# A change to a kernel

A Trainium2 kernel in raw Bass. Each change is traced through the code before it is run; then its result is given, and at the end why.

## The inputs

The reference program's inputs, by name, type and shape:

~~~text
x: float32 [4, 512, 512]
ctx_1024: float32 [4, 512, 256]
g_xattn: float32 [2]
g_ffn: float32 [2]
L0_xattn_in_proj_w: float32 [512, 256]
L0_xattn_conv_w: float32 [512, 4]
L0_xattn_conv_b: float32 [512]
L0_xattn_x_proj_w: float32 [48, 512]
L0_xattn_dt_proj_w: float32 [512, 16]
L0_xattn_dt_proj_b: float32 [512]
L0_xattn_A_log: float32 [512, 16]
L0_xattn_D: float32 [512]
L0_ffn_gate_weight: float32 [16, 512]
L0_ffn_expert_bias: float32 [16]
L0_ffn_gate_proj: float32 [16, 256, 512]
L0_ffn_up_proj: float32 [16, 256, 512]
L0_ffn_down_proj: float32 [16, 512, 256]
L0_ffn_shared_gate: float32 [256, 512]
L0_ffn_shared_up: float32 [256, 512]
L0_ffn_shared_down: float32 [512, 256]
L1_xattn_in_proj_w: float32 [512, 256]
L1_xattn_conv_w: float32 [512, 1, 4]
L1_xattn_conv_b: float32 [512]
L1_xattn_x_proj_w: float32 [48, 512]
L1_xattn_dt_proj_w: float32 [512, 16]
L1_xattn_dt_proj_b: float32 [512]
L1_xattn_A_log: float32 [512, 16]
L1_xattn_D: float32 [512]
L1_ffn_base_w: float32 [512, 512]
L1_ffn_base_b: float32 [512]
L1_ffn_router_w: float32 [8, 512]
L1_ffn_router_b: float32 [8]
L1_ffn_lora_A: float32 [8, 512, 16]
L1_ffn_lora_B: float32 [8, 16, 512]
~~~

## The kernel

This version passes the check below. Parts that the changes do not touch are left out, as marked.

~~~python
from contextlib import ExitStack
import concourse.bass as bass
from concourse import mybir
F32 = mybir.dt.float32
I32 = mybir.dt.int32
U32 = mybir.dt.uint32
ALU = mybir.AluOpType
ACT = mybir.ActivationFunctionType
AX = mybir.AxisListType
P = 128
NB, L, D = 4, 512, 512
DM, NS, DR, DC = 256, 16, 16, 4
ET, QT, KC = D // P, L // P, DM // P
NT = NB * QT
NE, TOPK, NGRP, GKEEP, SCALING = 16, 4, 4, 2, 2.5
GSZ = NE // NGRP
INNER = 256
IT = INNER // P
TILE = 256
RT = TILE // P
CHUNKS = (NB * L * TOPK + NE * (P - 1)) // P
FULL, HALF = 32, 15
NTILE = FULL + HALF
WGU = ET * INNER
WPK = 2 * WGU + IT * D
E1, RANK1, LSCALE = 8, 16, 2.0
MR = E1 * RANK1 + E1
EPS = 1e-5
# ... lines 29 to 39 left out
BLOCKS = [1 if k else RT for k in KINDS]
DONE = [sum(BLOCKS[:j]) for j in range(NTILE + 1)]
NCH = RT * FULL + HALF
PAIRS = TOPK * NT
PPR = 8
# ... lines 45 to 48 left out
def build(nc, t):
    with ExitStack() as ctx:
        def sb(name, shape, dt=F32):
            return ctx.enter_context(nc.sbuf_tensor(name, shape, dt))
        def sem(name):
            return ctx.enter_context(nc.semaphore(name))
        X = sb("x_res", [P, NT, D])
        Y = sb("y_scan", [P, NB, ET, L])
        DEL = sb("delta", [P, 2, ET, L])
        DU = sb("du", [P, 2, ET, L])
        DA = sb("decay", [P, 2, 2, L])
        W = sb("state", [P, 4, 2, L])
        BC = sb("bc_rows", [P, 4, 2, L])
        SW = sb("softplus_tmp", [P, ET, L])
        ZS = sb("z_gate", [P, QT, D])
        YSB = sb("expert_out", [P, RT, D])
        HB = sb("hidden", [P, 2, 2 * TILE])
        MW = sb("expert_w", [P, 2, WPK])
        CTX = sb("ctx_t", [P, KC, L])
        INW = sb("in_w", [P, KC, D])
        XPW = sb("xproj_w", [P, 2, ET, DR + 2 * NS])
        DTW = sb("dt_w", [DR + 2 * NS, D])
        CH = sb("chan", [P, 2, ET, CHC])
        AN = sb("neg_a", [P, 2, ET, NS])
        XDBL = sb("x_dbl", [DR + 2 * NS, L])
        ID = sb("ident", [P, P])
# ... lines 75 to 81 left out
        MV = sb("mean_var", [P, QT, 2])
        RS = sb("rstd", [P, QT])
        NBI = sb("neg_mean_rstd", [P, QT])
        RK = sb("rank", [P, NT, NE])
        CW = sb("route_w", [P, NT, NE])
        SEL = sb("selected", [P, NT, NE])
        SM = sb("small", [P, 8, QT * NE])
        SLU = sb("slots", [P, TOPK, NT], U32)
        CWK = sb("slot_w", [P, TOPK, NT])
        TE = sb("tile_expert", [P, NTILE], I32)
        def flat(ap):
            return ap.rearrange("p a b -> p (a b)")
        ST = SM[:, 7, 0:QT * 6].rearrange("p (q s) -> p q s", s=6)
        XN, XNT = Y[:, 2], Y[:, 3]
        T1, T2 = flat(ZS[:, 0:2]), flat(ZS[:, 2:4])
        IDX = SEL[:, :, :].rearrange("p t e -> p (t e)")[:, 0:NCH].bitcast(I32)
        FREE = MW[:, 1, 4 * L:]
        COUNT1 = FREE[:, 0:P]
        ROWID, NROWID, NROW1 = FREE[:, P:P + NT], FREE[:, P + NT:P + 2 * NT], FREE[:, P + 2 * NT:P + 2 * NT + PAIRS]
        CHUNK1 = SM[:, 5, 0:PAIRS]
        TAPS = [flat(YSB[:, :, :])[:, i * P:(i + 1) * P] for i in range(RT * D // P)]
        TAPS += [FREE[:, 2 * P + i * P:3 * P + i * P] for i in range(ET * (DC - 1) - len(TAPS))]
        ROWHOT = [v.rearrange("p (c r) -> p c r", r=P) for v in (flat(XN[:, 0:2]), flat(XN[:, 2:4]), T1)]
        CHUNKHOT = [v.rearrange("p (t k j) -> p t k j", k=TOPK, j=NCH) for v in (
# ... lines 106 to 114 stand in the diff
        BB = SW[:, 0, :]
        DAS = [DA[:, 0], DA[:, 1]] + [
            MW[:, 1, a * 2 * L:(a + 1) * 2 * L].rearrange("p (m n) -> p m n", m=2) for a in range(2)]
        XN1, XNT1 = [DEL[:, 0], DEL[:, 1]], [DU[:, 0], DU[:, 1]]
        MID, MIDT = BC[:, 0, 0:1].rearrange("p a (q n) -> p (a q) n", q=QT), BC[:, 1, 0]
# ... lines 120 to 123 left out
        MIDL = [bank[:, 0:2 * MR].rearrange("p (q m) -> p q m", m=MR) for bank in (PRE[0], AUX[0])]
        XT = PS[:, 0:2].rearrange("p a (k r) -> p a k r", k=ET // 2)
        bc_d = nc.dram_tensor("bc_d", (STAGES, 2 * NS, L), F32, kind="Internal").ap()
        xn_d = nc.dram_tensor("xn_d", (NB * L, D), F32, kind="Internal").ap()
        ys_d = nc.dram_tensor("ys_d", (NCH * P, D), F32, kind="Internal").ap()
        ys_c = ys_d.rearrange("(c p) n -> p c n", p=P)
# ... lines 130 to 132 left out
        ld_chan, ld_proj, ld_small, ld_shared = sem("ld_chan"), sem("ld_proj"), sem("ld_small"), sem("ld_shared")
        ld_x = [sem(f"ld_x{b}") for b in range(NB)]
        ld_inw, ld_dtw, ld_ffn1 = sem("ld_inw"), sem("ld_dtw"), sem("ld_ffn1")
        ctx_in, bc_stored = sem("ctx_in"), sem("bc_stored")
        bc_in = [sem(f"bc_in{u}") for u in range(BODY)]
        xn_stored = sem("xn_stored")
# ... lines 139 to 145 stand in the diff
        xproj_done, xdbl_ready, dt_done, dt_read = sem("xproj_done"), sem("xdbl_ready"), sem("dt_done"), sem("dt_read")
        e_ready, w1_ready, corr_ready, ln_ready = sem("e_ready"), sem("w1_ready"), sem("corr_ready"), sem("ln_ready")
        relu_added, bias_ready, bias_added = sem("relu_added"), sem("bias_ready"), sem("bias_added")
        delta_ready, seed_ready, du_ready = sem("delta_ready"), sem("seed_ready"), sem("du_ready")
        da_ready, mulb_done, scan_done = sem("da_ready"), sem("mulb_done"), sem("scan_done")
        mulc_done, w_free, y_half, y4_ready = sem("mulc_done"), sem("w_free"), sem("y_half"), sem("y4_ready")
        var_ready, std_step, std_ready, zn_ready, zs_ready = sem("var_ready"), sem("std_step"), sem("std_ready"), sem("zn_ready"), sem("zs_ready")
        yg_done, yt_done, xacc = sem("yg_done"), sem("yt_done"), sem("xacc")
        xn_ready, xnt_done, xnt_ready = sem("xn_ready"), sem("xnt_done"), sem("xnt_ready")
        router_done, sc_ready, ranked = sem("router_done"), sem("sc_ready"), sem("ranked")
        counted, counts_read, slots_ready = sem("counted"), sem("counts_read"), sem("slots_ready")
        split_ready, placed, rowhot, chunkhot = sem("split_ready"), sem("placed"), sem("rowhot"), sem("chunkhot")
        indexed, index_ready = sem("indexed"), sem("index_ready")
        shgu_done, shsil_ready, shh_ready, shdown_done, shacc = (
            sem("shgu_done"), sem("shsil_ready"), sem("shh_ready"), sem("shdown_done"), sem("shacc"))
        xt_done, xst_ready, gu_done, sil_ready, h_ready = (
            sem("xt_done"), sem("xst_ready"), sem("gu_done"), sem("sil_ready"), sem("h_ready"))
        hg_ready, y_done, yev, dve_step = sem("hg_ready"), sem("y_done"), sem("yev"), sem("dve_step")
        combined, exp_ready, shift_ready = sem("combined"), sem("exp_ready"), sem("shift_ready")
        mid_done, midg_ready, midt_done, midt_ready, ffn_done, x_final = (
            sem("mid_done"), sem("midg_ready"), sem("midt_done"), sem("midt_ready"), sem("ffn_done"), sem("x_final"))
# ... lines 167 to 170 left out
        def rows_of(j):
            if j % 2 == 0:
                return ZS[:, 0:RT]
            return Y[:, 3, 0:RT] if j < SWAP else CTX[:, :, :]
# ... lines 175 to 181 left out
        def rows_in(j):
            return 16 * sum(BLOCKS[i] for i in range(j % 2, j + 1, 2))
        def convs(s):
            return 3 * ET * (s - FIRST_B) if s else 0
        def lay(s):
# ... lines 187 to 192 stand in the diff
            if s < FIRST_B:
                k = i * HPT + c
                return k % NS, k // NS, k % BODY
            return i * BODY + c // 2, c % 2, c // 2
        def row_loads(s, i, c):
# ... lines 198 to 206 left out
        def _(sp):
            def load_ctx(s):
# ... lines 209 to 211 left out
                sp.dma_start(CTX[:, :, :], t["ctxT"].rearrange("(k p) n -> p k n", p=P)[:, :, b * L:(b + 1) * L]
                             ).then_inc(ctx_in, 16)
            def load_layer_in(layer):
                if layer:
                    sp.wait_ge(inproj_done, ET * NB)
                sp.dma_start(INW[:, :, :], t[f"in_wT{layer}"].rearrange("(k p) n -> p k n", p=P)).then_inc(ld_inw, 16)
# ... lines 218 to 221 left out
            def load_rows(s, n, u):
                src = bc_d[s].rearrange("(c n) l -> n c l", c=2)[n:n + 1, :, :]
                sp.dma_start(BC[:, u, :, :], src.rearrange("a c l -> (a c) l").partition_broadcast(P)
# ... lines 225 to 234 left out
            def load_tile_w(j, slot):
                if j >= 2:
                    sp.wait_ge(y_done, DONE[j - 1])
                at = expert_at(j)
# ... lines 239 to 241 left out
            def store_tile(j):
                sp.wait_ge(yev, DONE[j + 1])
                at, n = chunk_of(j), BLOCKS[j]
                sp.dma_start(ys_c[:, at:at + n, :], YSB[:, 0:n, :]).then_inc(ys_stored, 16)
# ... lines 246 to 256 left out
            for b in range(NB):
                sp.dma_start(X[:, b * QT:(b + 1) * QT, :], x_t[b]).then_inc(ld_x[b], 16)
            sp.dma_start(MW[:, 0, :], t["moe_w"][NE]).then_inc(ld_shared, 16)
            load_ctx(1)
            for s in range(NB):
# ... lines 262 to 270 left out
                if s:
                    sp.wait_ge(xn_ready, QT * s)
                    sp.dma_start(xn_t[s - 1], XN).then_inc(xn_stored, 16)
            sp.wait_ge(bc_stored, 16 * FIRST_B)
            for k in range(HS):
# ... lines 276 to 278 left out
                if k == 2 * HPT - 1:
                    sp.wait_ge(xn_ready, QT * NB)
# ... lines 281 to 311 left out
            sp.wait_ge(y_done, DONE[NTILE])
            for i in range(2):
                sp.wait_ge(tw_in[i], 16 * ((NTILE - i) // 2))
# ... lines 315 to 319 left out
            for b in range(NB - 1):
                sp.wait_ge(x_final, QT * (b + 1))
                sp.dma_start(out_t[b], X[:, b * QT:(b + 1) * QT, :]).then_inc(out_stored, 16)
            for q in range(QT):
                sp.wait_ge(x_final, QT * (NB - 1) + q + 1)
                sp.dma_start(out_t[NB - 1][:, q, :], X[:, (NB - 1) * QT + q, :]).then_inc(out_stored, 16)
            sp.wait_ge(out_stored, 16 * (NB - 1 + QT))
        @block.gpsimd
        def _(pool):
# ... lines 329 to 337 left out
            nc.gpsimd.affine_select(out=TRI[:, :, :], in_=TRI[:, :, :], compare_op=ALU.is_gt, fill=0.0, base=0,
                                    pattern=[[1, NE], [-1, NE]], channel_multiplier=0).then_inc(masks, 1)
            def mul_c(s, i, c):
# ... lines 341 to 346 left out
                nc.gpsimd.tensor_tensor(W[:, c % 4], W[:, c % 4], bcast2(BC[:, u, 1, :]), ALU.mult).then_inc(mulc_done, 1)
# ... lines 348 to 351 left out
            def gather_rows(j):
# ... lines 353 to 356 left out
                for r in range(BLOCKS[j]):
                    at = chunk_of(j) + r
                    nc.gpsimd.indirect_dma_start(
                        out=rows_of(j)[:, r, :], out_offset=None, in_=xn_d,
                        in_offset=bass.IndirectOffsetOnAxis(ap=IDX[:, at:at + 1], axis=0)).then_inc(xs_in[j % 2], 16)
# ... lines 362 to 371 left out
            for s in range(FIRST_B, STAGES):
                for i in range(TURNS):
                    for c in range(HPT):
                        mul_c(s, i, c)
                        m = TPS * (s - FIRST_B) + i * BODY + c // 2
                        if c % 2 == 0 and m + 2 < NTILE:
                            gather_rows(m + 2)
# ... lines 379 to 398 stand in the diff
            def conv_tap(s, pair):
                for et in (2 * pair, 2 * pair + 1):
                    conv_tap_one(s, et)
            def conv_tap_one(s, et):
                if s >= 2:
                    act.wait_ge(scan_done, HS * (s - 1) + PRE_SCAN)
                act.wait_ge(inproj_done, ET * s + et + 1)
                tap = nc.scalar.activation(DU[:, s % 2, et, :], pre_bank(s, et), ACT.Identity, bias=CH[:, lay(s), et, C_CB:C_CB + 1],
                                           scale=CH[:, lay(s), et, DC - 1:DC])
                if 1 <= s <= FIRST_B:
                    tap = nc.scalar.activation(DEL[:, s % 2, et, :], pre_bank(s, et), ACT.Copy)
                tap.then_inc(tap_first, 1)
            def make_taps(layer):
                if layer:
                    act.wait_ge(conv_done, ET * (NB - 1))
                for et in range(ET):
                    for j in range(DC - 1):
                        ins = nc.scalar.activation(TAPS[et * (DC - 1) + j], ID[:, :], ACT.Copy, scale=CH[:, layer, et, j:j + 1])
                ins.then_inc(taps_ready, 1)
            def silu_pair(s, pair):
                for et in (2 * pair, 2 * pair + 1):
                    act.wait_ge(conv_done, ET * (s - 1) + et + 1)
                    nc.scalar.activation(DU[:, s % 2, et, :], pre_bank(s, et), ACT.Silu).then_inc(u_ready, 1)
            def conv_silu(s):
                act.wait_ge(conv_step, convs(s) + 3 * ET)
                nc.scalar.activation(flat(DU[:, s % 2]), flat(DU[:, s % 2]), ACT.Silu).then_inc(u_ready, ET)
            def silu_one(s, et):
                act.wait_ge(conv_step, convs(s) + 3 * (et + 1))
                nc.scalar.activation(DU[:, s % 2, et, :], DU[:, s % 2, et, :], ACT.Silu).then_inc(u_ready, 1)
# ... lines 428 to 438 left out
            def step_abs_one(s, et):
                if 2 <= s < NB + 2:
                    act.wait_ge(yt_done, QT * (s - 1))
# ... lines 442 to 448 left out
                nc.scalar.activation(Y[:, yslot(s), et, :], dt_bank(s, et), ACT.Relu, bias=bias).then_inc(dt_read, 1)
# ... lines 450 to 457 left out
            def step_log(s):
                act.wait_ge(corr_ready, 2 * (s + 1))
                nc.scalar.activation(flat(DEL[:, s % 2]), flat(DEL[:, s % 2]), ACT.Ln, bias=1.0).then_inc(ln_ready, 2)
            def two(t, h):
                return flat(t[:, 2 * h:2 * h + 2])
            def exp_half(s, h):
                act.wait_ge(dt_read, ET * s + 2 * (h + 1))
                nc.scalar.activation(two(DEL[:, s % 2], h), two(DEL[:, s % 2], h), ACT.Exp, scale=-1.0).then_inc(e_ready, 1)
            def plus_half(s, h):
                act.wait_ge(e_ready, 2 * s + h + 1)
                act.wait_ge(delta_ready, 2 * s)
                nc.scalar.activation(two(SW, h), two(DEL[:, s % 2], h), ACT.Identity, bias=1.0).then_inc(w1_ready, 1)
            def log_half(s, h):
                act.wait_ge(corr_ready, 2 * s + h + 1)
                nc.scalar.activation(two(DEL[:, s % 2], h), two(DEL[:, s % 2], h), ACT.Ln, bias=1.0).then_inc(ln_ready, 1)
# ... lines 473 to 475 left out
            def seed_half(s, h):
                act.wait_ge(relu_added, 2 * s + h + 1)
                act.wait_ge(u_ready, ET * (s + 1))
                for et in (2 * h, 2 * h + 1):
                    ins = nc.scalar.activation(Y[:, yslot(s), et, :], DU[:, s % 2, et, :], ACT.Identity,
                                               scale=CH[:, lay(s), et, C_D:C_D + 1])
                ins.then_inc(seed_ready, 1)
            def z_gate(f):
                act.wait_ge(zn_ready, 2 * f + 1)
                b = f % NB
                for q in range(QT):
                    ins = nc.scalar.activation(ZS[:, q, :], X[:, b * QT + q, :], ACT.Silu, bias=NBI[:, q:q + 1],
                                               scale=RS[:, q:q + 1])
                ins.then_inc(zs_ready, 1)
            def norm(f, xn):
                act.wait_ge(zn_ready, 2 * f + 2)
                if 0 < f < NB:
                    act.wait_ge(xn_stored, 16 * f)
                for q in range(QT):
                    nc.scalar.activation(xn[:, q, :], X[:, (f % NB) * QT + q, :], ACT.Identity, bias=NBI[:, q:q + 1],
                                         scale=RS[:, q:q + 1]).then_inc(xn_ready, 1)
# ... lines 497 to 502 stand in the diff
            def rstd_exp(v):
                act.wait_ge(std_step, v + 1)
                nc.scalar.activation(RS[:, :], RS[:, :], ACT.Exp, scale=-0.5).then_inc(std_ready, 1)
            def decay(s, i, c):
                n = da_slots(s, i)
                state, half, _ = place(s, i, c)
                act.wait_ge(scan_done, i * HPT + (HS * s + c + 1 + PRE_SCAN - n))
                for m in range(2):
                    et = 2 * half + m
                    ins = nc.scalar.activation(DAS[c % n][:, m, 1:], DEL[:, s % 2, et, 1:], ACT.Exp,
                                               scale=AN[:, lay(s), et, state:state + 1])
                ins.then_inc(da_ready, 1)
            def keep_half(s):
                act.wait_ge(w_free, HS * s + NS + PRE_W)
                nc.scalar.activation(flat(Y[:, yslot(s), 0:2]), flat(PS[:, 0:2]), ACT.Copy).then_inc(y_half, 1)
            def mark_rows(n):
# ... lines 519 to 523 left out
                for c in range(PPR):
                    at = c % TOPK * NT + PPR // TOPK * n + c // TOPK
                    ins = nc.scalar.activation(hot[:, c, :], COUNT1, ACT.Abs, bias=NROW1[:, at:at + 1])
                ins.then_inc(placed, 1)
                act.wait_ge(placed, n + 1)
                for a in range(PPR // TOPK):
                    g = PPR // TOPK * n + a
                    own = flat(hot[:, TOPK * a:TOPK * a + TOPK, :])
                    ins = nc.scalar.activation(own, own, ACT.Relu, bias=ROWID[:, g:g + 1], scale=NROWID[:, g:g + 1])
                ins.then_inc(rowhot, 1)
# ... lines 534 to 543 left out
            def shared_tanh(b, it):
# ... lines 545 to 547 left out
                nc.scalar.activation(HB[:, it, :], AUX[0], ACT.Tanh, scale=0.5).then_inc(shsil_ready, 1)
# ... lines 549 to 560 left out
            def tile_out(j):
                if j:
                    act.wait_ge(ys_stored, j * 16)
                for r in range(BLOCKS[j]):
                    act.wait_ge(y_done, DONE[j] + r + 1)
                    nc.scalar.activation(YSB[:, r, :], out_bank(j, r), ACT.Copy).then_inc(yev, 1)
# ... lines 567 to 679 left out
            def tile_turn(s, i, prep):
                p = s + 1
                for u in range(BODY):
# ... lines 683 to 695 left out
                    if s == FIRST_B and n == 0:
                        act.wait_ge(w_free, HS * FIRST_B + PRE_W)
                        nc.scalar.activation(flat(Y[:, 0, 2:4]), flat(PS[:, 0:2]), ACT.Copy).then_inc(y4_ready, 1)
# ... lines 699 to 709 left out
                    if j < NTILE - 1:
# ... lines 711 to 720 left out
                    if j < NTILE - 1:
# ... lines 722 to 728 left out
            for s in range(FIRST_B, STAGES):
                act.wait_ge(delta_ready, 2 * (s + 1))
                for i in range(TURNS):
                    tile_turn(s, i, s + 1 < STAGES)
            act.wait_ge(ld_ffn1, 16 * 4)
# ... lines 734 to 745 stand in the diff
                    if l:
# ... lines 747 to 753 stand in the diff
        def _(pe):
            def in_proj(s, pair):
                pe.wait_ge(ctx_in, 16 * (s + 1))
                pe.wait_ge(ld_inw, 16 * (lay(s) + 1))
                if s:
                    pe.wait_ge(dt_read, ET * s)
                for et in (2 * pair, 2 * pair + 1):
                    if pair and s:
                        pe.wait_ge(u_ready, ET * s + et - 1)
                    for k in range(KC):
                        mm = nc.tensor.matmul(pre_bank(s, et), INW[:, k, et * P:(et + 1) * P], CTX[:, k, :],
                                              start=(k == 0), stop=(k == KC - 1))
                    mm.then_inc(inproj_done, 1)
            def in_one(s, et):
# ... lines 768 to 771 left out
                for k in range(KC):
                    mm = nc.tensor.matmul(pre_bank(s, et), INW[:, k, et * P:(et + 1) * P], CTX[:, k, :],
                                          start=(k == 0), stop=(k == KC - 1))
                mm.then_inc(inproj_done, 1)
            def conv(s, et):
# ... lines 777 to 779 left out
                nc.tensor.matmul(bank, ID[:, :], DU[:, s % 2, et, :], start=True, stop=True)
                for j in range(DC - 1):
                    sh = DC - 1 - j
                    mm = nc.tensor.matmul(bank[:, sh:], TAPS[et * (DC - 1) + j], DEL[:, s % 2, et, 0:L - sh],
# ... lines 784 to 789 left out
            def x_some(s, ets):
                pe.wait_ge(ld_proj, 32)
                for et in ets:
                    pe.wait_ge(u_ready, ET * s + et + 1)
                    mm = nc.tensor.matmul(PRE[0][0:DR + 2 * NS, :], XPW[:, lay(s), et, :], DU[:, s % 2, et, :],
# ... lines 795 to 824 left out
            def y_transposes(f, y, lts):
                pe.wait_ge(yg_done, f + 1)
                for lt in lts:
                    if lt >= 2:
                        pe.wait_ge(xacc, QT * f + lt - 1)
                    for et in range(ET):
                        mm = nc.tensor.transpose(AUX[lt % 2][:, et * P:(et + 1) * P], y[:, et, lt * P:(lt + 1) * P], ID[:, :])
                    mm.then_inc(yt_done, 1)
            def norm_transposes(f, xn, ks):
                pe.wait_ge(xn_ready, QT * (f + 1))
# ... lines 835 to 847 left out
            def shared_in(b, it):
# ... lines 849 to 853 left out
                for g in range(2):
                    for k in range(ET):
                        at = g * WGU + k * INNER + it * P
                        mm = nc.tensor.matmul(AUX[g], MW[:, 0, at:at + P], XNT[:, k, :], start=(k == 0), stop=(k == ET - 1))
                mm.then_inc(shgu_done, 1)
            def shared_out(b, qs):
                pe.wait_ge(shh_ready, IT * (b + 1))
                for q in qs:
                    for it in range(IT):
                        at = 2 * WGU + it * D
# ... lines 864 to 866 left out
            def tile_transposes(j, h):
# ... lines 868 to 870 left out
                for k in range(2):
                    for r in range(BLOCKS[j]):
                        at = (2 * h + k) * P
# ... lines 874 to 882 left out
            def tile_in(j):
# ... lines 884 to 886 left out
                for it in range(IT):
                    pe.wait_ge(h_ready, j * 2 + (it - 1 + PRE_H))
                    for g in range(2):
                        for k in range(ET):
                            at = g * WGU + k * INNER + it * P
# ... lines 892 to 894 left out
            def tile_out(j, it):
                u = j
                pe.wait_ge(h_ready, j * 2 + (it + 1 + PRE_H))
                for r in range(BLOCKS[j]):
                    if it == 0 and DONE[j] + r >= 2:
                        pe.wait_ge(yev, DONE[j] + r - 1)
                    at = 2 * WGU + it * D
# ... lines 902 to 913 left out
            for s in range(FIRST_B):
# ... lines 915 to 924 left out
                for c in range(HPT):
# ... lines 926 to 938 left out
                    if c == 5 and g >= 0:
                        pe.wait_ge(xacc, QT * (f + 1))
# ... lines 941 to 979 left out
            nc.tensor.matmul(AUX[1][:, 0:NT * NE], ON[:, :], sel, start=True, stop=True).then_inc(counted, 1)
# ... lines 981 to 1001 left out
            def tile_turn(s, i, prep):
                p = s + 1
                for u in range(BODY):
# ... lines 1005 to 1009 left out
                    for it in range(IT):
                        if j < NTILE - 1:
# ... lines 1012 to 1027 left out
            pe.wait_ge(xst_ready, 2 * NTILE)
            pe.wait_ge(yev, DONE[NTILE])
            def base(b, q):
                xnt = XNT1[b % 2]
                for k in range(ET):
                    nc.tensor.matmul(PS[:, q], xnt[:, k, q * P:(q + 1) * P], BW[:, k, :], start=(k == 0),
                                     stop=(k == ET - 1))
            for b in range(NB + 1):
                f, l = NB + b, b - 1
                if l >= 0:
                    if l:
                        pe.wait_ge(x_final, QT * l)
# ... lines 1040 to 1045 stand in the diff
                    mm.then_inc(midt_done, 1)
                if b < NB:
# ... lines 1048 to 1054 stand in the diff
                                         skip_group_check=True).then_inc(ffn_done, 1)
                if b < NB:
                    xnt = XNT1[b % 2]
                    norm_transposes(f, XN1[b % 2], range(ET))
                    pe.wait_ge(xnt_ready, ET * (f + 1))
# ... lines 1060 to 1065 left out
        def _(dve):
            steps = [0]
            def link(ins):
                steps[0] += 1
                ins.then_inc(dve_step, 1)
                dve.wait_ge(dve_step, steps[0])
            def conv(s, pair, taps=range(DC - 1)):
                sl = s % 2
                for m in taps:
                    j = DC - 2 - m
                    for h in range(2):
# ... lines 1077 to 1081 left out
                        nc.vector.scalar_tensor_tensor(
                            out=DU[:, sl, et, sh:], in0=pre_bank(s, et)[:, 0:L - sh], scalar=CH[:, lay(s), et, j:j + 1],
                            in1=DU[:, sl, et, sh:], op0=ALU.mult, op1=ALU.add).then_inc(conv_step, 1)
            def conv_one(s, et):
                for m in range(DC - 1):
# ... lines 1087 to 1092 left out
                    nc.vector.scalar_tensor_tensor(
                        out=DU[:, s % 2, et, sh:], in0=pre_bank(s, et)[:, 0:L - sh], scalar=CH[:, lay(s), et, j:j + 1],
                        in1=DU[:, s % 2, et, sh:], op0=ALU.mult, op1=ALU.add).then_inc(conv_step, 1)
# ... lines 1096 to 1102 left out
            def first_relu(h):
                sw = two(SW, h)
                dve.wait_ge(corr_ready, h + 1)
                nc.vector.tensor_tensor(sw, sw, two(Y[:, 0], h), ALU.add).then_inc(relu_added, 1)
# ... lines 1107 to 1116 left out
            def step_relu(s, h):
                sw = two(SW, h)
                dve.wait_ge(corr_ready, 2 * s + h + 1)
                nc.vector.tensor_tensor(sw, two(Y[:, yslot(s)], h), sw, ALU.subtract).then_inc(relu_added, 1)
# ... lines 1121 to 1125 left out
            def delta_u(s, h):
# ... lines 1127 to 1130 left out
                nc.vector.tensor_tensor(du, du, flat(DEL[:, s % 2, 2 * h:2 * h + 2]), ALU.mult).then_inc(du_ready, 1)
            def stats(b):
                for q in range(QT):
                    ins = nc.vector.bn_stats(ST[:, q, :], X[:, b * QT + q, :])
                link(ins)
                for q in range(QT):
                    ins = nc.vector.bn_aggr(MV[:, q, :], ST[:, q, :])
                link(ins)
                nc.vector.tensor_scalar(RS[:, :], MV[:, :, 1], EPS, None, ALU.add).then_inc(var_ready, 1)
            def scan_gate(f, y, src):
                dve.wait_ge(zs_ready, f + 1)
                nc.vector.tensor_tensor(flat(y), src, flat(ZS[:, :, :]), ALU.mult).then_inc(yg_done, 1)
            def gate_halves(f):
# ... lines 1144 to 1147 left out
                nc.vector.tensor_tensor(flat(y[:, 0:2]), flat(y[:, 0:2]), flat(ZS[:, 0:2]), ALU.mult).then_inc(yg_done, 1)
            def scan_add(f, lts, gate):
                for lt in lts:
                    dve.wait_ge(yt_done, QT * f + lt + 1)
                    xr = X[:, (f % NB) * QT + lt, :]
                    nc.vector.scalar_tensor_tensor(out=xr, in0=AUX[lt % 2], scalar=TG[:, gate:gate + 1], in1=xr, op0=ALU.mult,
                                                   op1=ALU.add).then_inc(xacc, 1)
            def norm_bias(v):
                dve.wait_ge(std_ready, v + 1)
# ... lines 1157 to 1168 left out
            def route(b0, b1, work, rank1, rank2):
# ... lines 1170 to 1185 left out
                top, lo, hi2 = row(3, gn), row(3, gn, gn), row(3, gn, 2 * gn)
# ... lines 1187 to 1202 left out
                for q in range(nq):
                    ins = nc.vector.max(out=largest[:, q, :], in_=masked[:, q, :])
# ... lines 1205 to 1225 left out
            def slots():
# ... lines 1227 to 1283 left out
                def of_rank(out, v):
                    for k in range(TOPK):
                        ins = nc.vector.scalar_tensor_tensor(out=parts[k], in0=RK[:, :, :], scalar=float(k + 1), in1=v,
                                                             op0=ALU.is_equal, op1=ALU.mult)
                    link(ins)
                    for k in range(TOPK):
                        ins = nc.vector.reduce_sum(out[:, k, :], parts[k], AX.X)
                    link(ins)
                of_rank(slk, slot)
                nc.vector.tensor_copy(SLU[:, :, :], slk).then_inc(slots_ready, 1)
                at = lambda v: v.rearrange("p (k t) -> p k t", k=TOPK)
# ... lines 1295 to 1319 left out
            def mul_b(s, i, c):
                _, h, u = place(s, i, c)
# ... lines 1322 to 1336 left out
            def add_y(s, k):
# ... lines 1338 to 1340 left out
                nc.vector.tensor_tensor(y, y, W[:, k % 4], ALU.add).then_inc(w_free, 1)
# ... lines 1342 to 1355 left out
            def shared_add(b, qs):
                for q in qs:
                    dve.wait_ge(shdown_done, QT * b + q + 1)
                    xr = X[:, b * QT + q, :]
# ... lines 1360 to 1381 left out
            for s in range(FIRST_B):
# ... lines 1383 to 1385 left out
                for c in range(HPT):
# ... lines 1387 to 1401 left out
                    if c == 5 and f >= 0:
                        scan_add(f, (2, 3), 0)
                        dve.wait_ge(xacc, QT * (f + 1))
# ... lines 1405 to 1416 left out
                for c in range(HPT):
# ... lines 1418 to 1422 left out
                    if c == 3:
                        dve.wait_ge(ld_x[s], 16)
                        if s:
                            dve.wait_ge(xn_ready, QT * s)
# ... lines 1427 to 1492 left out
                        conv_one(s + 1, n - 2)
                    if prep and n == TPS - 1:
                        delta_u(s + 1, 0)
            for s in range(FIRST_B, STAGES):
                for i in range(TURNS):
# ... lines 1498 to 1515 stand in the diff
                dve.wait_ge(mid_done, b + 1)
                for h in range(2):
                    ins = nc.vector.tensor_tensor(v8(0)[:, 2 * h:2 * h + 2, :], MIDL[h][:, :, E1 * RANK1:],
                                                  RB[:, :].unsqueeze(1).to_broadcast([P, 2, E1]), ALU.add)
                link(ins)
# ... lines 1521 to 1532 stand in the diff
                link(nc.vector.reduce_sum(m, v8(3), AX.X))
                link(nc.vector.reciprocal(m, m))
                link(nc.vector.tensor_scalar(m, m, LSCALE, None, ALU.mult))
                link(nc.vector.tensor_tensor(v8(3), v8(3), over_e(m), ALU.mult))
                if b:
                    dve.wait_ge(midt_done, b)
                by_expert = lambda v: v.rearrange("p q (e r) -> p q e r", r=RANK1)
                for h in range(2):
                    gates = v8(3)[:, 2 * h:2 * h + 2, :].unsqueeze(3).to_broadcast([P, 2, E1, RANK1])
                    ins = nc.vector.tensor_tensor(by_expert(MID[:, 2 * h:2 * h + 2, :]),
                                                  by_expert(MIDL[h][:, :, 0:E1 * RANK1]), gates, ALU.mult)
                ins.then_inc(midg_ready, 1)
            def lora_add(b):
                dve.wait_ge(bias_added, b + 1)
                for q in range(QT):
                    dve.wait_ge(ffn_done, QT * b + q + 1)
# ... lines 1549 to 1571 stand in the diff
def _layouts(a):
    import numpy as np
    f = {k: np.asarray(v) for k, v in a.items()}
    c = np.ascontiguousarray
    out = {"x": c(f["x"]), "ctxT": c(f["ctx_1024"].reshape(NB * L, DM).T),
           "gates": c(np.concatenate([f["g_xattn"], f["g_ffn"]])[None, :])}
    order = list(range(DR, DR + 2 * NS)) + list(range(DR))
    for layer in range(2):
        g = lambda n: f[f"L{layer}_xattn_{n}"]
        out[f"in_wT{layer}"] = c(g("in_proj_w").T)
        out[f"chan{layer}"] = c(np.concatenate(
            [g("conv_w").reshape(D, DC), g("conv_b")[:, None], g("dt_proj_b")[:, None], g("D")[:, None], g("A_log")], axis=1))
        out[f"xprojT{layer}"] = c(g("x_proj_w")[order].T)
        out[f"dtT{layer}"] = c(g("dt_proj_w").T)
    def packed(gate, up, down):
        n = gate.shape[0]
        rows = [w.transpose(0, 2, 1).reshape(n, ET, P, INNER).transpose(0, 2, 1, 3).reshape(n, P, WGU) for w in (gate, up)]
        rows.append(down.transpose(0, 2, 1).reshape(n, IT, P, D).transpose(0, 2, 1, 3).reshape(n, P, IT * D))
        return np.concatenate(rows, axis=2)
# ... lines 1591 to 1598 left out
    out["loraA"] = c(np.concatenate(
        [f["L1_ffn_lora_A"].transpose(1, 0, 2).reshape(D, E1 * RANK1), f["L1_ffn_router_w"].T], axis=1))
    out["loraB"] = c(f["L1_ffn_lora_B"].reshape(E1 * RANK1, D))
# ... lines 1602 to 1614 left out
~~~

## The check

Each version is built for the chip and then run in the instruction-level simulator with its race detector on. The run must end, and the outputs must be finite and agree with the reference within bounds. A version can fail by a data race, a semaphore race, a deadlock, NaN or inf, wrong values, a read of memory that it has not written, or a refusal by the build. The simulator fills memory that was never written with NaN and refuses most reads of bytes that still belong to an earlier tile. The race detector takes semaphore waits and drains, with what follows from them, as order. Queue order serves between TensorE's matmuls and transposes, except in the row-tile case below; on another engine it does not order a compute instruction's write after an earlier compute instruction's read, whatever the distance. It also counts as data races, when nothing orders them, two engines on one PSUM bank and 32-partition quadrant, reads included; two matmuls from different row tiles of one tiling mode into one bank and quadrant; and two Pool instructions in which different Q7 cores both read or both write the same 16 partitions, the cores being counted from each operand's start partition. A wait on an engine's compute instruction covers its earlier compute instructions. Most reads of SBUF or PSUM bytes last written under another tensor's name are refused, padding included.

## Change 1, to the kernel above

~~~diff
--- before.py
+++ after.py
@@ -106,9 +106,6 @@
             flat(YSB[:, :, :])[:, 0:PPR * NCH], T2[:, 0:PPR * NCH], FREE[:, 2 * L - PPR * NCH:2 * L])]
         XST = flat(ZS[:, RT:QT]).rearrange("p (k r) -> p k r", k=ET)
         HT = HB[:, :, :].rearrange("p s (i r) -> p s i r", i=IT)
-        GK = [W[:, 0:2].rearrange("p a b n -> p (a b) n"), W[:, 2:4].rearrange("p a b n -> p (a b) n"),
-              DA[:, :, :, :].rearrange("p a b n -> p (a b) n"),
-              MW[:, 1, 0:QT * D].rearrange("p (q n) -> p q n", q=QT)]
         BW = MW[:, 0, 0:ET * D].rearrange("p (k n) -> p k n", k=ET)
         LA = MW[:, 0, ET * D:ET * D + ET * MR].rearrange("p (k n) -> p k n", k=ET)
         LB = MW[:, 1, QT * D:QT * D + D]
@@ -139,7 +136,7 @@
         xs_in = [sem(f"xs_in{i}") for i in range(2)]
         tw_in = [sem(f"tw_in{i}") for i in range(2)]
         ys_stored, out_stored = sem("ys_stored"), sem("out_stored")
-        gathered = [sem(f"gathered{q}") for q in range(QT)]
+        gathered = [[sem(f"gathered{i}_{q}") for q in range(QT)] for i in range(2)]
         masks, zeroed, a_ready, tg_ready, counts = sem("masks"), sem("zeroed"), sem("a_ready"), sem("tg_ready"), sem("counts")
         inproj_done, tap_first, conv_step, u_ready = sem("inproj_done"), sem("tap_first"), sem("conv_step"), sem("u_ready")
         taps_ready, conv_done = sem("taps_ready"), sem("conv_done")
@@ -187,6 +184,15 @@
             return s // NB
         def yslot(s):
             return s % 2 if s < NB else s - NB
+        def gathered_row(b, q, k):
+            if b == 0:
+                return ((DEL[:, 0, 0:2], DEL[:, 0, 2:4]), (DU[:, 0, 0:2], DU[:, 0, 2:4]), (ZS[:, 0:2], ZS[:, 2:4]),
+                        (HB, YSB))[q][k // 2][:, k % 2, :]
+            if b == 2:
+                return ((HB, YSB), (CTX, INW), (BC[:, 2], BC[:, 3]), (Y[:, 0, 0:2], Y[:, 0, 2:4]))[q][k // 2][:, k % 2, :]
+            if q == QT - 1:
+                return MW[:, 1, k * D:(k + 1) * D]
+            return ((W[:, 0], W[:, 1]), (W[:, 2], W[:, 3]), (DA[:, 0], DA[:, 1]))[q][k // 2][:, k % 2, :]
         def da_slots(s, turn):
             return 4 if s < FIRST_B else 2
         def place(s, i, c):
@@ -379,20 +385,32 @@
             def add_bias(b):
                 pool.wait_ge(bias_ready, 1)
                 pool.wait_ge(xn_ready, QT * (NB + b + 1))
+                if b + 1 < NB:
+                    pool.wait_ge(xacc, QT * (NB + b + 1) + 1)
                 xr = X[:, b * QT:(b + 1) * QT, :]
                 nc.gpsimd.tensor_tensor(xr, xr, BB.unsqueeze(1).to_broadcast([P, QT, D]), ALU.add).then_inc(bias_added, 1)
+            def gather_slots(b):
+                for q in range(QT):
+                    if b == 2 and q == 0:
+                        pool.wait_ge(combined, TOPK * QT)
+                    if b == 2 and q == QT - 1:
+                        pool.wait_ge(yt_done, QT * (NB + 1))
+                    if b == 3 and q == 0:
+                        pool.wait_ge(combined, TOPK * QT * 2)
+                    for k in range(TOPK):
+                        at = b * QT + q
+                        nc.gpsimd.indirect_dma_start(
+                            out=gathered_row(b, q, k), out_offset=None, in_=ys_d,
+                            in_offset=bass.IndirectOffsetOnAxis(ap=SLU[:, k, at:at + 1], axis=0)).then_inc(gathered[b % 2][q], 16)
+            pool.wait_ge(ys_stored, 16 * NTILE)
+            gather_slots(0)
             pool.wait_ge(w_free, HS * STAGES + PRE_W)
-            pool.wait_ge(ys_stored, 16 * NTILE)
-            for g in range(NT):
-                b, q = g // QT, g % QT
-                if b:
-                    pool.wait_ge(combined, TOPK * QT * (b - 1) + (TOPK - 1) * QT + q + 1)
-                for k in range(TOPK):
-                    nc.gpsimd.indirect_dma_start(
-                        out=GK[q][:, k, :], out_offset=None, in_=ys_d,
-                        in_offset=bass.IndirectOffsetOnAxis(ap=SLU[:, k, g:g + 1], axis=0)).then_inc(gathered[q], 16)
-                if q == QT - 1 and b:
-                    add_bias(b - 1)
+            gather_slots(1)
+            gather_slots(2)
+            add_bias(0)
+            gather_slots(3)
+            add_bias(1)
+            add_bias(2)
             add_bias(NB - 1)
         @block.scalar
         def _(act):
@@ -497,6 +515,9 @@
             def rstd(v):
                 rstd_log(v)
                 rstd_exp(v)
+            def rstd_root(v):
+                act.wait_ge(var_ready, v + 1)
+                nc.scalar.activation(RS[:, :], RS[:, :], ACT.Sqrt).then_inc(std_ready, 1)
             def rstd_log(v):
                 act.wait_ge(var_ready, v + 1)
                 nc.scalar.activation(RS[:, :], RS[:, :], ACT.Ln).then_inc(std_step, 1)
@@ -734,12 +755,11 @@
             nc.scalar.activation(BB, BB, ACT.Copy, scale=TG[:, 3:4]).then_inc(bias_ready, 1)
             for b in range(NB + 1):
                 f, l = NB + b, b - 1
-                if b < NB:
-                    rstd(2 * f)
                 if l >= 0:
                     act.wait_ge(shift_ready, l + 1)
                     nc.scalar.activation(SM[:, 1, 0:QT * E1], SM[:, 0, 0:QT * E1], ACT.Exp).then_inc(exp_ready, 1)
                 if b < NB:
+                    rstd_root(2 * f)
                     z_gate(f)
                 if l >= 0:
                     act.wait_ge(midt_done, l + 1)
@@ -747,7 +767,7 @@
                         act.wait_ge(ffn_done, QT * l)
                     nc.scalar.activation(MIDT, PRE[1], ACT.Copy).then_inc(midt_ready, 1)
                 if b < NB:
-                    rstd(2 * f + 1)
+                    rstd_root(2 * f + 1)
                     norm(f, XN1[b % 2])
                     norm_t(f, XNT1[b % 2], range(ET))
         @block.tensor
@@ -1040,6 +1060,7 @@
                     base(l, 0)
                     base(l, 1)
                     base(l, 2)
+                    base(l, 3)
                     pe.wait_ge(midg_ready, l + 1)
                     for q in range(QT):
                         mm = nc.tensor.transpose(PRE[1][:, q * P:(q + 1) * P], MID[:, q, :], ID[:, :])
@@ -1048,7 +1069,6 @@
                     y_transposes(f, Y[:, b], (0, 1))
                     y_transposes(f, Y[:, b], (2, 3))
                 if l >= 0:
-                    base(l, 3)
                     pe.wait_ge(midt_ready, l + 1)
                     for q in range(QT):
                         nc.tensor.matmul(PS[:, q], MIDT[:, q * P:(q + 1) * P], LB, start=False, stop=True,
@@ -1498,18 +1518,31 @@
                     tile_turn(s, i, s + 1 < STAGES)
             add_y(s, HS - 2)
             add_y(s, HS - 1)
-            def combine(b):
-                steps_kq = [(k, q) for q in range(QT) for k in range(TOPK)] if b == 0 else [
-                    (k, q) for k in range(TOPK) for q in range(QT)]
-                for n, (k, q) in enumerate(steps_kq):
-                    if k:
-                        dve.wait_ge(combined, TOPK * QT * b + n - (QT if b else 1) + 1)
-                    else:
-                        dve.wait_ge(gathered[q], 16 * TOPK * (b + 1))
-                    xr, g = X[:, b * QT + q, :], b * QT + q
-                    nc.vector.scalar_tensor_tensor(out=xr, in0=GK[q][:, k, :], scalar=CWK[:, k, g:g + 1], in1=xr,
-                                                   op0=ALU.mult, op1=ALU.add).then_inc(combined, 1)
-                dve.wait_ge(combined, TOPK * QT * (b + 1))
+            def combine_one(b, n, q, k, last):
+                if k:
+                    dve.wait_ge(combined, TOPK * QT * b + n - last + 1)
+                else:
+                    dve.wait_ge(gathered[b % 2][q], 16 * TOPK * (b // 2 + 1))
+                xr, g = X[:, b * QT + q, :], b * QT + q
+                nc.vector.scalar_tensor_tensor(out=xr, in0=gathered_row(b, q, k), scalar=CWK[:, k, g:g + 1], in1=xr,
+                                               op0=ALU.mult, op1=ALU.add).then_inc(combined, 1)
+            def combine(b, lo, hi):
+                for n in range(lo, hi):
+                    combine_one(b, n, n % QT, n // QT, QT)
+            def row_stats(b, q):
+                dve.wait_ge(combined, TOPK * QT * b + TOPK * (q + 1))
+                return nc.vector.bn_stats(ST[:, q, :], X[:, b * QT + q, :])
+            def variances():
+                for q in range(QT):
+                    ins = nc.vector.bn_aggr(MV[:, q, :], ST[:, q, :])
+                link(ins)
+                link(nc.vector.tensor_scalar(RS[:, :], MV[:, :, 1], EPS, None, ALU.add))
+                nc.vector.reciprocal(RS[:, :], RS[:, :]).then_inc(var_ready, 1)
+            def tail_stats(b):
+                for q in range(QT):
+                    ins = nc.vector.bn_stats(ST[:, q, :], X[:, b * QT + q, :])
+                link(ins)
+                variances()
             v8 = lambda i: SM[:, i, 0:QT * E1].rearrange("p (q e) -> p q e", e=E1)
             over_e = lambda v: v.unsqueeze(2).to_broadcast([P, QT, E1])
             def lora_logits(b):
@@ -1521,12 +1554,14 @@
                 m = SM[:, 2, 0:QT]
                 link(nc.vector.reduce_max(m, v8(0), AX.X))
                 nc.vector.tensor_tensor(v8(0), v8(0), over_e(m), ALU.subtract).then_inc(shift_ready, 1)
-            def lora_gates(b):
+            def lora_shares(b):
                 m = SM[:, 2, 0:QT]
                 dve.wait_ge(exp_ready, b + 1)
                 link(nc.vector.reduce_sum(m, v8(1), AX.X))
                 link(nc.vector.reciprocal(m, m))
                 link(nc.vector.tensor_tensor(v8(1), v8(1), over_e(m), ALU.mult))
+            def lora_gates(b):
+                m = SM[:, 2, 0:QT]
                 rank_of(v8(3), v8(1), E1, TRI[:, 0:E1, 0:E1], flat(SW[:, 1:2]), flat(SW[:, 2:3]))
                 link(nc.vector.tensor_scalar(v8(3), v8(3), 2.0, None, ALU.is_lt))
                 link(nc.vector.tensor_tensor(v8(3), v8(3), v8(1), ALU.mult))
@@ -1549,23 +1584,38 @@
                     xr = X[:, b * QT + q, :]
                     nc.vector.scalar_tensor_tensor(out=xr, in0=PS[:, q], scalar=TG[:, 3:4], in1=xr, op0=ALU.mult,
                                                    op1=ALU.add).then_inc(x_final, 1)
+            for q in range(QT):
+                for k in range(TOPK):
+                    combine_one(0, TOPK * q + k, q, k, 1)
+                if q < QT - 1:
+                    row_stats(0, q)
+            link(row_stats(0, QT - 1))
+            variances()
             for b in range(NB + 1):
                 f, l = NB + b, b - 1
-                if b < NB:
-                    combine(b)
-                    dve.wait_ge(xn_ready, QT * f)
-                    stats(b)
+                if 0 < b < NB:
+                    combine(b, QT, TOPK * QT)
                 if l >= 0:
                     lora_logits(l)
+                if 0 < b < NB:
+                    dve.wait_ge(combined, TOPK * QT * (b + 1))
+                    dve.wait_ge(xn_ready, QT * f)
+                    tail_stats(b)
+                if l >= 0:
+                    lora_shares(l)
                 if b < NB:
                     norm_bias(2 * f)
                 if l >= 0:
                     lora_gates(l)
                 if b < NB:
                     scan_gate(f, Y[:, b], flat(Y[:, b]))
+                    if b + 1 < NB:
+                        combine(b + 1, 0, 2)
                     scan_add(f, range(QT), 1)
                     dve.wait_ge(xacc, QT * (f + 1))
-                    stats(b)
+                    tail_stats(b)
+                    if b + 1 < NB:
+                        combine(b + 1, 2, QT)
                     norm_bias(2 * f + 1)
                 if l >= 0:
                     lora_add(l)
~~~

### Trace

1. Hunks in order.
- The `GK` views of W, DA and MW slot 1 go.
- `gathered` becomes two sets of four semaphores.
- `gathered_row(b,q,k)` is new. b=0 uses DEL[:,0], DU[:,0], ZS, HB, YSB. b=2 uses HB, YSB, CTX, INW, BC[:,2:4], Y[:,0]. b=1 and 3 use W, DA, MW[:,1].
- Pool: the gathers are regrouped, the first set is issued before the `w_free` wait, and `add_bias` gets an `xacc` wait.
- ACT: `rstd_root` (Sqrt) replaces Ln/Exp in the tail, and the lora Exp comes first.
- PE: `base(l, 3)` moves ahead of the `midg_ready` wait.
- DVE: combine is split and software-pipelined, statistics add a reciprocal, and `lora_gates` is split.

2. Shapes. D = L = 512 and 2*TILE = 512. HB is [P,2,512], YSB [P,2,512], CTX and INW [P,2,512], and BC[:,2], W[:,0], DA[:,0] are [P,2,512]. DEL[:,0,0:2], ZS[:,0:2] and Y[:,0,0:2] are also [P,2,512]. `[:, k % 2, :]` gives [P,512] each time, and k//2 is 0 or 1. MW[:,1,k*D:(k+1)*D] ends at 2048, where LB starts. All are SBUF, legal for the gather and for VectorE. No tensor grows. Four semaphores are added; the printed `sem` calls come to about 110 against the 256 on the core, of which some are reserved.

3. Is the early gather of b=0 safe while the last scan stage still runs? Pool waits `ys_stored, 16 * NTILE` = 752, every store complete. Each store waits `yev`, which waits `y_done`, which follows `h_ready`. So YSB has been read, HB's last PE reads are over, and ZS (rows of tile 46 and XST) has been consumed. `lay` is s // NB and `yslot` is s - NB up to 3, so the last stage is 7 and works in DEL[:,1] and DU[:,1]. Slot 0 belongs to stage 6, whose ACT, DVE and PE uses precede the tile-46 work on those engines. `tile_turn(s, i, s + 1 < STAGES)` prepares nothing in stage 7. SLU was written on DVE before the tile work. The early set is ordered.

4. Does b=1 still meet free buffers? `pool.wait_ge(w_free, HS * STAGES + PRE_W)` stands before `gather_slots(1)`. The last `add_y` follows all scans and `mulc_done`, so W and DA are free, and MW slot 1 is free by step 3.

5. b=2. q0 waits `combined` >= 16, so all sixteen combines of b=0, including the q=3 reads of HB and YSB, are over. q1 takes CTX and INW: CTX's last readers are transposes of odd tiles, INW's the in-projection of stage 7, all before the last `y_done`. q2 takes BC[:,2] and BC[:,3]: their readers `mul_b` and `mul_c` lie behind the final `w_free`. MID is in BC[:,0] and MIDT in BC[:,1], so no overlap. q3 takes Y[:,0] and waits `yt_done` >= QT*5 = 20. Stages f=0..3 give 16 and f=4 gives 4, so both transpose pairs of Y[:,0] are complete. Later gates use Y[:,1..3].

6. b=3 reuses W, DA, MW and waits `combined` >= 32, all of b=1. Closed.

7. Can `gathered` be met by the wrong increments? `gathered[0][q]` gets 4*16 = 64 for b=0 and 128 after b=2. The b=2 increments are issued only after `combined` 16, when each 64 wait has passed. `gathered[1][q]`: 64 for b=1, then 128, issued after `combined` 32. The Trainium skill (DMA: Bandwidth & Descriptors) warns that two DMAs in flight on one semaphore can fill a partial count. Here the wait is for the total of all four, so no partial count serves.

8. Combine dependencies. For b=0, n = 4q+k and last=1, so the wait is for n, the previous k. For b>=1, n=4 waits 16b+1, which is n=0 of the same q, and n=15 waits 16b+12, which is n=11. Splits 0:2, 2:4 and 4:16 cover each n once, in order. `row_stats(0,q)` waits 4(q+1), correct for the q-major order. `link(row_stats(0, 3))` covers all four rows before `bn_aggr`.

9. RS, MV, ST reuse. b=0 lost the `xn_ready` 16 wait before RS is written. ACT's f=3 norm precedes its tile activations, and DVE has waited on those for `h_ready`, so the old reads are ordered. For b>=1, `dve.wait_ge(xn_ready, QT * f)` stands before `tail_stats`. The second statistics come after `zs_ready` (inside `scan_gate`), so `z_gate` has read RS. MV's reader `norm_bias` ends in `zn_ready`, which precedes `xn_ready`.

10. Values. RS = var+eps is linked, the reciprocal raises `var_ready`, and Sqrt gives 1/sqrt(var+eps), the same quantity as Exp(-0.5*Ln). `var_ready` still rises twice per f, so 2f+1 = 9 at f=4 matches. `std_step` is waited only in `rstd_exp`, which the tail no longer calls. The skill's measured 58 ULP for sqrt is small.

11. Do ACT and DVE block each other at b=1? DVE gives `shift_ready`, then `var_ready`, then waits `exp_ready`. ACT waits `shift_ready`, does Exp, then waits `var_ready`. DVE then waits `std_ready`, writes `midg_ready`, and waits `zs_ready`; ACT's `z_gate` needs only the zn count from `norm_bias`. No cycle. SM rows: ST is row 7, lora uses rows 0 to 3, and m is not touched by the printed statistics.

12. Pool cycle? `add_bias(0)` waits `xacc` 21, the first add at b=1. Before it DVE needs gathers of b=1 and `combine(2,0,2)`, both issued earlier; q3 of b=2 needs only `yt_done` 20. `lora_add(0)`, which waits `bias_added` 1, comes after that add. `add_bias(1)` waits 25; before it `combine(3,0,2)` needs `gather_slots(3)`, issued ahead of it. `add_bias(2)` waits 29 at b=3; `add_bias(3)` has no such wait. All drain. X[b] is rewritten after `xn_ready` for that block, hence after all its statistics and norm reads.

13. `base(l, 3)` earlier: does PS[:,3] share a bank with something live? The bank definitions are left out. The printed use helps: the old call stood before the `midt_ready` wait with PRE[1] unread, and after `y_transposes` with AUX still being read by `scan_add`, so aliasing those would already have collided. PRE[0] is not excluded outright by printed lines; nothing printed shows an alias. `x_final` QT*l precedes the call, so the old PS[:,3] is read. It clears only its own bank's bits. XNT1[l%2] is complete by the earlier `xnt_ready` wait, and the next writer of that slot comes later.

14. Weighing: no ordering gap, count error or cycle was found. The riskiest new access is the b=0 gather into DEL[:,0], DU[:,0], ZS, HB and YSB during stage 7, closed by `pool.wait_ge(ys_stored, 16 * NTILE)` and the stage's use of slot 1. The residue is the unseen bank layout. The forecast is a pass.

Verdict before the run: it passes the check (chance of passing: 85 in 100).

### Result

The version passed the check. It also gave the right result on a Trainium2 chip.

## Why change 1 passed

A near version failed with a semaphore race:

~~~text
SemaphoreRace: DVE (I-12027) waits for semaphore $124 gathered0 >= 64, which can be met by Pool (I-2401) (incremented it to 16), Pool (I-2404) (incremented it to 32), Pool (I-2407) (incremented it to 48), Pool (I-2410) (incremented it to 64) and also by Pool (I-2410) (incremented it to 64), Pool (I-2450) (incremented it to 80), Pool (I-2453) (incremented it to 96), Pool (I-2456) (incremented it to 112): on hardware the wait may pass after either.
~~~

From that version to this one:

~~~diff
--- before.py
+++ after.py
@@ -137,5 +137,5 @@
         tw_in = [sem(f"tw_in{i}") for i in range(2)]
         ys_stored, out_stored = sem("ys_stored"), sem("out_stored")
-        gathered = [sem(f"gathered{q}") for q in range(QT)]
+        gathered = [[sem(f"gathered{i}_{q}") for q in range(QT)] for i in range(2)]
         masks, zeroed, a_ready, tg_ready, counts = sem("masks"), sem("zeroed"), sem("a_ready"), sem("tg_ready"), sem("counts")
         inproj_done, tap_first, conv_step, u_ready = sem("inproj_done"), sem("tap_first"), sem("conv_step"), sem("u_ready")
@@ -402,5 +402,5 @@
                         nc.gpsimd.indirect_dma_start(
                             out=gathered_row(b, q, k), out_offset=None, in_=ys_d,
-                            in_offset=bass.IndirectOffsetOnAxis(ap=SLU[:, k, at:at + 1], axis=0)).then_inc(gathered[q], 16)
+                            in_offset=bass.IndirectOffsetOnAxis(ap=SLU[:, k, at:at + 1], axis=0)).then_inc(gathered[b % 2][q], 16)
             pool.wait_ge(ys_stored, 16 * NTILE)
             gather_slots(0)
@@ -1523,5 +1523,5 @@
                     dve.wait_ge(combined, TOPK * QT * b + n - last + 1)
                 else:
-                    dve.wait_ge(gathered[q], 16 * TOPK * (b + 1))
+                    dve.wait_ge(gathered[b % 2][q], 16 * TOPK * (b // 2 + 1))
                 xr, g = X[:, b * QT + q, :], b * QT + q
                 nc.vector.scalar_tensor_tensor(out=xr, in0=gathered_row(b, q, k), scalar=CWK[:, k, g:g + 1], in1=xr,
~~~

The place easiest to break is the gather semaphore. `gather_slots(1)` is issued with no wait on the combines or on the gathers of block 0, so both sets can be in flight at once. With one semaphore per q, the wait for 64 that block 0 makes could be met by block 0's four increments, or by a mixture with block 1's. The message names this: `gathered0 >= 64`, met by I-2401 to I-2410 (to 64), and also by increments that run on through I-2450, I-2453 and I-2456 to 112. The DMA page gives the chip's reason: a DMA runs on up to 16 engines that finish independently, and two DMAs in flight on one semaphore can fill a count early, so stale rows could be read. No harm on a chip was run.

Here `.then_inc(gathered[b % 2][q], 16)` separates neighbouring blocks. Blocks sharing a set are 0 with 2 and 1 with 3. `pool.wait_ge(combined, TOPK * QT)` (16) precedes block 2's gathers and `TOPK * QT * 2` (32) block 3's, so each wait for 64 has passed before that set rises further. The wait `16 * TOPK * (b // 2 + 1)` gives 64, 64, 128, 128. In the kernel before the change, the Pool wait on `combined` before each regather of q protected the single semaphore.

The trace in hindsight. The forecast was right. Step 7 decided it: two sets, totals of 64 and 128, and the `combined` waits at 16 and 32 between uses of one set. It did not say that `gather_slots(1)` overlaps block 0's gathers and waits, which is why two sets are needed. Step 14 ranked the early gather into HB, YSB and the rest as riskiest; the near version's failure was on the semaphore instead. Steps 3, 5 and 13 rested on left-out lines: tile-turn ordering, the last readers of CTX and INW, and the PSUM bank layout. The pass settles those doubts for the simulator: no race or bank conflict was reported. The chip result was right, but it does not by itself prove order.

To carry over. When DMA gathers are issued further ahead of their consumer, check for each semaphore that the increments of the next set are ordered after the wait on the previous set or after the increments which that wait counts; otherwise each set in flight needs its own semaphore, unless the wait is for the total of all the sets in flight.
